# A change to a kernel

A Trainium2 kernel in raw Bass. Each change is traced through the code before it is run; then its result is given, and at the end why.

## The inputs

The reference program's inputs, by name, type and shape:

~~~text
x: float32 [4, 512, 128]
ctx_1024: float32 [4, 77, 128]
L0_xattn_Wq: float32 [128, 128]
L0_xattn_bq: float32 [128]
L0_xattn_Wk: float32 [128, 128]
L0_xattn_bk: float32 [128]
L0_xattn_Wv: float32 [128, 128]
L0_xattn_bv: float32 [128]
L0_xattn_Wo: float32 [128, 128]
L0_xattn_bo: float32 [128]
L0_ffn_w_router: float32 [8, 128]
L0_ffn_Wg: float32 [8, 256, 128]
L0_ffn_Wu: float32 [8, 256, 128]
L0_ffn_Wd: float32 [8, 128, 256]
L0_ffn_sg: float32 [256, 128]
L0_ffn_su: float32 [256, 128]
L0_ffn_sd: float32 [128, 256]
L1_attn_W_qkv: float32 [384, 128]
L1_xattn_ln_media_w: float32 [128]
L1_xattn_ln_media_b: float32 [128]
L1_xattn_ln_lat_w: float32 [128]
L1_xattn_ln_lat_b: float32 [128]
L1_xattn_Wq: float32 [128, 1024]
L1_xattn_bq: float32 [1024]
L1_xattn_Wkv: float32 [128, 2048]
L1_xattn_bkv: float32 [2048]
L1_xattn_Wout: float32 [1024, 128]
L1_xattn_bout: float32 [128]
L1_ffn_cn_w1: float32 [128, 128]
L1_ffn_cn_b1: float32 [128]
L1_ffn_cn_w2: float32 [128, 64]
L1_ffn_cn_b2: float32 [64]
L1_ffn_cn_w3: float32 [64, 32]
L1_ffn_cn_b3: float32 [32]
L1_ffn_cn_w4: float32 [32, 1]
L1_ffn_cn_b4: float32 [1]
L1_ffn_gc_w1: float32 [128, 64]
L1_ffn_gc_b1: float32 [64]
L1_ffn_gc_w2: float32 [64, 32]
L1_ffn_gc_b2: float32 [32]
L1_ffn_gc_w3: float32 [32, 1]
L1_ffn_gc_b3: float32 [1]
L1_ffn_adaptive_range: float32 [1]
~~~

## The kernel

This version passes the check below. Parts that the changes do not touch are left out, as marked.

~~~python
from contextlib import ExitStack
import concourse.bass as bass
from concourse import mybir
F32 = mybir.dt.float32
F32R = mybir.dt.float32r
U32 = mybir.dt.uint32
ACT = mybir.ActivationFunctionType
ALU = mybir.AluOpType
AX = mybir.AxisListType
P = 128
B, S, D = 4, 512, 128
NT = S // P
TILES = B * NT
CK = 77
NH = 16
DH = D // NH
# ... lines 17 to 23 stand in the diff
KB = (KEYS + P - 1) // P
E, HID = 8, 256
EXPERTS = E + 1
HB = HID // P
# ... lines 28 to 37 left out
SCALE_W = DW ** -0.5
# ... lines 39 to 42 left out
LN = {key: n for n, key in enumerate(LN_KEYS)}
def chunk_rows(c):
    return min(P, NH * CK - P * c)
def chunk_heads(c):
    first = P * c // CK
    return first, (P * c + chunk_rows(c) - 1) // CK - first + 1
# ... lines 49 to 51 left out
        at = CK * h
# ... lines 53 to 58 left out
def between0(tt):
    b, t = divmod(tt, NT)
# ... lines 61 to 82 left out
def early_batch(e_all, after):
    b, rest = divmod(e_all - after - EXPERTS + 1, EXPERTS)
    return b if rest == 0 and 0 <= b < B - 1 else None
def lane_a_tasks():
    t = [("xT", "A", b) for b in range(B)] + [("rb", 0), ("ctxT",)] + [("rb", b) for b in range(1, B)]
    t += [("xT", "B", 0), ("qT0", 0)]
    for tt in range(TILES):
        t += [("pT", tt, g) for g in range(3)]
        for kind, b in between0(tt):
            t += {"cT": [("cT", b)], "x": [("xT", "B", b)], "q": [("qT0", b)], "media": [("mediaT",)], "xC": [("xT", "C", b)]}.get(kind, [])
# ... lines 93 to 95 left out
    t += [("qT", 0), ("qT", 1), ("xT", "D", B - 1)] + [("qkv", B - 1, i) for i in range(NT)] + [("latT", 0), ("qT", 2), ("qT", 3)]
# ... lines 97 to 106 left out
    return {key: n for n, key in enumerate(t)}
def lane_v_tasks():
    t = [("k0",), ("v0",), ("cb0",)] + [("oA", b) for b in range(B)]
    for tt in range(TILES):
        if tt:
            t += [("pv0", tt - 1)]
        for kind, b in between0(tt):
            t += {"y": [("yB", b)], "route": [("router", b)]}.get(kind, [])
# ... lines 115 to 121 left out
    t += [("kv", 0), ("kv", 1)] + [("oD", 0, h) for h in range(2)]
# ... lines 123 to 125 left out
                t += [("back", 0), ("back", 1)]
            t += [("twist", c, b)]
    t += [("back", b) for b in range(B - 2, B)]
    return {key: n for n, key in enumerate(t)}
# ... lines 130 to 137 stand in the diff
def step_tasks(p):
    t = {}
# ... lines 140 to 154 stand in the diff
    if p in LAT_STEPS:
        t.setdefault(9, []).append(("latT", LAT_STEPS[p]))
    return t
def splits(tasks, slot):
# ... lines 159 to 167 stand in the diff
    for p in range(STEPS):
        for slot in range(SLOTS):
            t += step_tasks(p).get(slot, [])
    return {key: n for n, key in enumerate(t + EPILOGUE)}
PJ = proj_tasks()
def decoder(nc, x, ctx, wq0, bq0, wk0, bk0, wv0, bv0, wo0, bo0, w_router, w_g, w_u, w_d, s_g, s_u, s_d, w_qkv,
# ... lines 174 to 176 left out
    with es:
        def sb(name, shape, dt=F32):
            return es.enter_context(nc.sbuf_tensor(name, shape, dt))
        def sem(name):
            return es.enter_context(nc.semaphore(name))
# ... lines 182 to 186 left out
        XT = sb("XT", [P, B, S])
        Y = sb("Y", [P, B, NT, D])
        big_at = nc.sbuf_base
        BIG = sb("BIG", [P, 6656])
# ... lines 191 to 193 left out
        wq1s = sb("wq1s", [P, INNER])
        medt_at = nc.sbuf_base
        MEDT = sb("MEDT", [P, B, KEYS_PAD - S])
# ... lines 197 to 216 left out
        wout1s = sb("wout1s", [P, INNER // P, D])
        b1s = sb("b1s", [P, 3, INNER // P])
# ... lines 219 to 250 left out
        QA = [[sb(f"QA{r}{h}", [P, S], F32R) for h in range(2)] for r in range(3)]
        KA = [[sb(f"KA{r}{h}", [P, KEYS_PAD], F32R) for h in range(2)] for r in range(3)]
        QB = [[sb(f"QB{r}{h}", [P, S], F32R) for h in range(2)] for r in range(3)]
        KBt = [[sb(f"KB{r}{h}", [P, KEYS_PAD], F32R) for h in range(2)] for r in range(3)]
        mxm = sb("mxm", [P, 2, 2, NT])
        mxt = sb("mxt", [P, 2, 2, NT])
        cmx = sb("cmx", [P, 2, 2, NT])
# ... lines 258 to 264 stand in the diff
        wgT, wuT, wdT = (vflat[:, NW * n:NW * n + NW].rearrange("p (k d) -> p k d", d=P) for n in range(3))
        def over(name, at, shape):
            return nc.alloc_sbuf_tensor_at(name, shape, F32R, offset=at)
        UPHI = over("UPHI", reg_at, [P, 2, EXPERTS * HB, P])
        UPLO = over("UPLO", vxa_at, [P, 2, EXPERTS * HB, P])
        XHI = over("XHI", reg_at + 4 * (6400 - 2 * S), [P, 2, S])
        XLO = over("XLO", xt_at, [P, B, S])
        WQHI, WQLO = over("WQHI", big_at + 4 * 5184, [P, INNER]), over("WQLO", wq1_at, [P, INNER])
# ... lines 273 to 278 stand in the diff
        GX = REG[:, 0:1024].rearrange("p (r n) -> p r n", r=2)
        SM = BIG[:, 0:2 * NH * CK].rearrange("p (r n) -> p r n", r=2)
        PT0 = BIG[:, 2560:2560 + 2 * CHUNKS * P].rearrange("p (r c n) -> p r c n", r=2, c=CHUNKS)
# ... lines 282 to 286 left out
        bv1b = BIG[:, 5120:5120 + NHP * P].rearrange("p (c n) -> p c n", c=NHP)
# ... lines 288 to 299 left out
        PX = BIG[:, 0:2048].rearrange("p (r n) -> p r n", r=4)
        RD = BIG[:, 2048:2048 + S]
        OT = REG[:, 0:NHP * S].rearrange("p (c n) -> p c n", c=NHP)
        wkv1s = REG[:, 6400 - 2 * INNER:6400]
# ... lines 304 to 309 left out
        PS = es.enter_context(nc.psum_tensor("PS", [P, 8, 512], F32))
        def bank_a(n):
            return PS[:, 4 + n % 2, :]
        def bank_v(n):
            return PS[:, 6 + n % 2, :]
        x_in = [sem(f"x_in{b}") for b in range(B)]
        ctx_in, w0_in, moe_in, qkv_in, perc_in, cn_in, wkv_in = (sem(n) for n in ("ctx_in", "w0_in", "moe_in", "qkv_in", "perc_in", "cn_in", "wkv_in"))
        consts = sem("consts")
        a_full, a_free, v_full, v_free = (sem(n) for n in ("a_full", "a_free", "v_full", "v_free"))
        var_ready, rstd_ready, x_ready = sem("var_ready"), sem("rstd_ready"), sem("x_ready")
        dve_seq, act_seq = sem("dve_seq"), sem("act_seq")
        sq_ready, ss_ready, rn_ready, diag_ready = (sem(n) for n in ("sq_ready", "ss_ready", "rn_ready", "diag_ready"))
        dots_ready, sim_ready, exp_ready = sem("dots_ready"), sem("sim_ready"), sem("exp_ready")
        xr_ready = sem("xr_ready")
        wide_hi, wide_lo, lathi_ready, latlo_ready, med_ready = (sem(n) for n in ("wide_hi", "wide_lo", "lathi_ready", "latlo_ready", "med_ready"))
        uphi_ready, uplo_ready, xhi_ready, xlo_ready = (sem(n) for n in ("uphi_ready", "uplo_ready", "xhi_ready", "xlo_ready"))
        vbd_in, bv1_ready, setup_done = (sem(n) for n in ("vbd_in", "bv1_ready", "setup_done"))
        s0_ready, s0_sub, p0_ready = (sem(n) for n in ("s0_ready", "s0_sub", "p0_ready"))
        dl_ready, etop_ready = sem("dl_ready"), sem("etop_ready")
        g_ready, u_ready, silu_ready, h_ready = (sem(n) for n in ("g_ready", "u_ready", "silu_ready", "h_ready"))
        vx_ones, sqq_ready, ssq_ready, lnorm_ready, pow_ready, qkn_ready, spe_ready, sp_ready, kvb_ready = (
            sem(n) for n in ("vx_ones", "sqq_ready", "ssq_ready", "lnorm_ready", "pow_ready", "qkn_ready", "spe_ready", "sp_ready", "kvb_ready"))
        pj_full, pj_free, hi_ready, twin_ready = (sem(n) for n in ("pj_full", "pj_free", "hi_ready", "twin_ready"))
        mu_full, mu_free, cm_ready = (sem(n) for n in ("mu_full", "mu_free", "cm_ready"))
# ... lines 334 to 339 stand in the diff
        WIDE = ([(wq1s[:, 512 * n:512 * n + 512], WQHI[:, 512 * n:512 * n + 512], WQLO[:, 512 * n:512 * n + 512]) for n in range(2)]
                + [(MEDT[:], MEDHI[:], MEDLO[:])]
# ... lines 342 to 353 stand in the diff
                sp.dma_start(XS["0"][:, NT * b:NT * b + NT, :], x[b].rearrange("(t p) d -> p t d", p=P)).then_inc(x_in[b], 16)
            sp.dma_start(ctx_sb[:], ctx.rearrange("b k d -> k b d")).then_inc(ctx_in, 16)
            for dst, src in ((wq0s, wq0), (wk0s, wk0), (wv0s, wv0), (wo0s, wo0)):
                sp.dma_start(dst[:], src).then_inc(w0_in, 16)
            for n, src in enumerate((bq0, bk0, bv0)):
# ... lines 359 to 367 left out
            for n, src in enumerate((med_w, med_b, lat_w, lat_b)):
# ... lines 369 to 372 left out
            sp.dma_start(b1s[:, 1, :], bkv1[:, 0:NHP]).then_inc(perc_in, 16)
            sp.dma_start(b1s[:, 2, :], bkv1[:, NHP:2 * NHP]).then_inc(perc_in, 16)
# ... lines 375 to 380 left out
            for n, src in enumerate((cb1_, cb2_, cb3_)):
                sp.dma_start(cnb[0:src.shape[0], n:n + 1], src.rearrange("(p a) -> p a", a=1)).then_inc(cn_in, 16)
            sp.dma_start(cnb[:, 3:4], cb4_.partition_broadcast(P)).then_inc(cn_in, 16)
            for n, src in enumerate((gb1, gb2)):
# ... lines 385 to 393 left out
            for p in range(PAIRS):
                r = p % 3
                sp.wait_ge(pj_free, PJ["c", p] + 1)
                for h in range(2):
                    row = DW * (1 - h)
# ... lines 399 to 405 left out
        def _(pool):
# ... lines 407 to 426 left out
            for n, (fill, off) in enumerate(((1.0, -64), (-1.0, -64), (-1.0, 64), (1.0, 64))):
                cols = twist[:, 32 * n:32 * n + 32]
# ... lines 429 to 431 left out
            def settled(ins):
                setup[0] += 1
                ins.then_inc(setup_done, 1)
                pool.wait_ge(setup_done, setup[0])
# ... lines 436 to 449 left out
            for r in range(3):
                for h in range(2):
                    lo = DW * (1 - h)
                    settled(pool.memset(QB[r][h][lo:lo + DW, :].bitcast(F32), 0.0))
                    settled(pool.memset(KBt[r][h][lo:lo + DW, :].bitcast(F32), 0.0))
            for r in range(3):
                for h in range(2):
                    lo = DW * (1 - h)
# ... lines 458 to 467 left out
            def split_x(b):
                pool.wait_ge(xhi_ready, b + 1)
                pool.wait_ge(v_full, LV["router", b] + 1)
                pool.tensor_tensor(XLO[:, b, :], XT[:, b, :], XHI[:, b % 2, :].bitcast(F32), ALU.subtract).then_inc(xlo_ready, 1)
            def split_w(e):
                pool.wait_ge(uphi_ready, e + 1)
                blocks = slice(HB * e, HB * e + HB)
                pool.tensor_tensor(UPLO[:, :, blocks, :], up_weights[:, :, blocks, :], UPHI[:, :, blocks, :].bitcast(F32),
                                   ALU.subtract).then_inc(uplo_ready, 1)
            def split_wide(n):
                whole, lead, rest = WIDE[n]
                pool.wait_ge(wide_hi, n + 1)
                pool.tensor_tensor(rest, whole, lead.bitcast(F32), ALU.subtract).then_inc(wide_lo, 1)
            def split_lat(b):
                pool.wait_ge(lathi_ready, b + 1)
                pool.tensor_tensor(LATLO[:, b, :], LATT[:, b, :], LATHI[:, b, :].bitcast(F32), ALU.subtract).then_inc(latlo_ready, 1)
# ... lines 484 to 509 left out
            rstd(("D", 0))
            rstd(("lat", 0))
            split_lat(0)
            split_wide(5)
# ... lines 514 to 520 stand in the diff
                for h in range(2):
                    own, other = slice(DW * h, DW * h + DW), slice(DW * (1 - h), DW * (1 - h) + DW)
                    pool.wait_ge(hi_ready, 6 * p + {"Q": 0, "K": 2, "Kt": 4}[kind] + h + 1)
                    if kind == "Q":
                        dst, src = QB[r][h][own, :], QA[r][h][own, :]
                    elif kind == "K":
                        dst, src = KA[r][h][other, 0:S], KA[r][h][own, 0:S]
                    else:
                        dst, src = KA[r][h][other, S:KEYS_PAD], KA[r][h][own, S:KEYS_PAD]
                    pool.tensor_copy(dst, src.bitcast(F32)).then_inc(twin_ready, 1)
                    pool.wait_ge(twin_ready, 6 * p + {"Q": 0, "K": 2, "Kt": 4}[kind] + h + 1)
            def residual1(b):
                pool.wait_ge(x_ready, LN["lat", b] + 1)
                pool.tensor_tensor(xtile("D", b), xtile("D", b), CB1[:].unsqueeze(1).broadcast_to([P, NT, D]), ALU.add).then_inc(xr_ready, 1)
                pool.wait_ge(xr_ready, B + b + 1)
# ... lines 536 to 541 stand in the diff
            pool.wait_ge(v_free, LV["cb1",] + 1)
            residual1(0)
            for p in range(STEPS):
                for slot in range(SLOTS):
# ... lines 546 to 551 stand in the diff
                        elif slot == 4:
                            rstd_alone(("lat", LAT_STEPS[p]))
                        elif slot == 8:
                            residual1(LAT_STEPS[p])
# ... lines 556 to 558 left out
                    if p % NHP == 1 and p > 1 and slot == 7:
                        rstd_alone(("E", p // NHP - 1))
# ... lines 561 to 565 left out
        def _(act):
            def evac(key, dst, rows=P, cols=512, func=ACT.Copy, shape=None, **kw):
                n = LA[key]
                act.wait_ge(a_full, n + 1)
                src = bank_a(n)[0:rows, 0:cols]
# ... lines 571 to 582 left out
            for b in range(B):
                evac(("rb", b), RBv[:, b, :])
                if b == 0:
                    evac(("ctxT",), ctxT[:].rearrange("p b k -> p (b k)"), cols=B * CK)
                for j in range(NT):
                    act.wait_ge(sim_ready, NT * b + j + 1)
                    act.activation(EX[:, b % 2, j, :], EX[:, b % 2, j, :], ACT.Exp,
# ... lines 590 to 594 left out
            def exp0(tt):
                act.wait_ge(s0_sub, tt + 1)
                act.activation(SM[:, tt % 2, :], SM[:, tt % 2, :], ACT.Exp, scale=SCALE_N).then_inc(p0_ready, 1)
            def exp_top(b):
                act.wait_ge(dl_ready, b + 1)
                act.activation(etop[:, b, :], dl[:, b, :], ACT.Exp).then_inc(etop_ready, 1)
            input0(0)
            def split_x(b):
# ... lines 603 to 605 left out
                act.activation(XHI[:, b % 2, :], XT[:, b, :], ACT.Copy).then_inc(xhi_ready, 1)
            def split_w(e):
# ... lines 608 to 610 left out
                act.activation(UPHI[:, :, blocks, :], up_weights[:, :, blocks, :], ACT.Copy).then_inc(uphi_ready, 1)
            queries0(0)
            exp0(0)
            for tt in range(TILES):
# ... lines 615 to 621 left out
                act.activation(PT0[0:chunk_rows(9), tt % 2, 9, :], bank_a(n)[0:chunk_rows(9), P:2 * P], ACT.Copy).then_inc(a_free, 1)
# ... lines 623 to 626 left out
                for kind, b in between0(tt):
# ... lines 628 to 633 left out
                    elif kind == "media":
# ... lines 635 to 638 left out
                        act.activation(MEDT[:, :, CK:CK + 1], MEDT[:, :, CK - 1:CK], ACT.Copy).then_inc(med_ready, 1)
# ... lines 640 to 647 left out
            def qkv(b):
                for t in range(NT):
# ... lines 650 to 653 left out
                    act.activation(VXv[:, b, t, 0:D], bank_a(n)[:, 2 * D:3 * D], ACT.Copy).then_inc(a_free, 1)
# ... lines 655 to 659 left out
            def split_wide(n):
                act.activation(WIDE[n][1], WIDE[n][0], ACT.Copy).then_inc(wide_hi, 1)
            for n in range(B * EXPERTS * HB):
# ... lines 663 to 665 left out
                act.activation(SG[:, n % 4, :], PS[:, n % 2, :], ACT.Silu).then_inc(silu_ready, 1)
# ... lines 667 to 686 left out
            def soft_exp(b):
                act.wait_ge(qkn_ready, b + 1)
                act.activation(QD[:, b], QD[:, b], ACT.Exp).then_inc(spe_ready, 1)
                act.activation(KD[:, b], KD[:, b], ACT.Exp).then_inc(spe_ready, 1)
# ... lines 691 to 694 left out
            def latents(b):
                evac(("latT", b), LATT[:, b, :], func=ACT.Identity, scale=lnw[:, 2:3], bias=lnw[:, 3:4])
                act.wait_ge(a_free, LA["latT", b] + 1)
                act.activation(LATHI[:, b, :], LATT[:, b, :], ACT.Copy).then_inc(lathi_ready, 1)
# ... lines 699 to 704 left out
            evac(("qT", 0), QTD[:, 0, :])
            evac(("qT", 1), QTD[:, 1, :])
# ... lines 707 to 713 left out
            act.activation(SSQ[last], SSQ[last], ACT.Ln, scale=LN_SCALE).then_inc(act_seq, 1)
            act.wait_ge(act_seq, 1)
            act.activation(SSQ[last], SSQ[last], ACT.Exp, scale=-0.5, bias=lnb[:]).then_inc(lnorm_ready, 1)
# ... lines 717 to 719 left out
            def hi(key, h):
                kind, p = key
                r, hp = p % 3, p % NHP
                n = PJ[key]
                own = slice(DW * h, DW * h + DW)
                act.wait_ge(pj_full, n + 1)
                if p >= 3 and kind == "Q" and h == 0:
                    act.wait_ge(sw_ready, SLOTS * (p - 2))
                if kind == "Q":
                    dst, width, bias = QA[r][h][own, :], S, b1s[own, 0, hp:hp + 1]
                elif kind == "K":
                    dst, width, bias = KA[r][h][own, 0:S], S, b1s[own, 1, hp:hp + 1]
# ... lines 732 to 737 stand in the diff
            def head_sums(head):
                h = head % 2
                own, sums = slice(DW * h, DW * h + DW), slice(DW * (1 - h), DW * (1 - h) + DW)
                act.wait_ge(pv_ready, KB * (head + 1))
                if head >= 2:
                    act.wait_ge(on_ready, head - 1)
                act.activation(RD[own, :], PS[sums, 4 + h, :], ACT.Ln).then_inc(ln_ready, 1)
                act.wait_ge(ln_ready, head + 1)
                act.activation(RD[own, :], RD[own, :], ACT.Exp, scale=-1.0).then_inc(rd_ready, 1)
            for key in PROLOGUE:
# ... lines 748 to 753 stand in the diff
                    for b in range(2, B):
                        soft_ln(b)
                elif key[0] == "qT":
                    evac(key, QTD[:, key[1], :])
            for p in range(STEPS):
                tasks = step_tasks(p)
                for slot in range(SLOTS):
                    g = SLOTS * p + slot
                    j = slot % KB
                    rows = min(P, KEYS - P * j)
                    act.wait_ge(sw_ready, g + 1)
# ... lines 765 to 772 stand in the diff
                        lat_lead(LAT_STEPS[p - 1])
            head_sums(2 * PAIRS - 1)
            act.wait_ge(on_ready, 2 * PAIRS)
# ... lines 776 to 778 left out
            global_layers = ((gact1[:], 64, ACT.Gelu, 1.0 / S, gnb[0:64, 0:1]), (gact2[:], 32, ACT.Gelu, 1.0, gnb[0:32, 1:2]),
# ... lines 780 to 782 left out
            for c, group, layer in [(c, group, layer) for c in range(CYCLES) for group in coupling_groups(c) for layer in range(4)]:
                dst, func, scale, bias = layers[layer]
                for b in group:
# ... lines 786 to 789 left out
                    evac(("cn", c, layer, b), dst[:, b, :], func=func, scale=scale, bias=bias)
                if c == 0 and layer < 3:
                    if layer == 2:
                        act.wait_ge(coef_ready, 1)
                    gdst, rows, func, scale, bias = global_layers[layer]
                    evac(("gn", layer), gdst, rows=rows, cols=B, func=func, scale=scale, bias=bias)
        @block.vector
        def _(dve):
# ... lines 798 to 811 left out
            def norm_apply(key, src, dst, rows=P):
                n = LN[key]
                dve.wait_ge(rstd_ready, n + 1)
                for t in range(NT):
                    ins = dve.tensor_scalar(dst[0:rows, t, :], src[0:rows, t, :], mv[0:rows, n, t, 0:1], rs[0:rows, n, t:t + 1],
                                            ALU.subtract, ALU.mult)
# ... lines 818 to 822 left out
            for b in range(B):
                dve.wait_ge(sq_ready, NT * (b + 1))
                cols = slice(NT * b, NT * b + NT)
                dve.tensor_scalar_max(ss[:, cols], ss[:, cols], 1e-37).then_inc(ss_ready, 1)
# ... lines 827 to 830 left out
            def sims(b):
                for j in range(NT):
# ... lines 833 to 839 left out
                    dve.tensor_tensor(EX[:, b % 2, j, :], PS[:, j, :], GX[:, n % 2, :], ALU.mult).then_inc(sim_ready, 1)
            def out_a(b):
                n = LV["oA", b]
                cols = slice(NT * b, NT * b + NT)
# ... lines 844 to 879 left out
            def max_sub(tt):
# ... lines 881 to 887 left out
                dve.tensor_tensor(SM[:, r, :].rearrange("p (a h k) -> p a h k", a=HG, h=HPG), scores,
                                  top0.unsqueeze(3).broadcast_to([P, HG, HPG, CK]), ALU.subtract).then_inc(s0_sub, 1)
# ... lines 890 to 904 left out
            def route(b):
# ... lines 906 to 912 left out
                dve.tensor_tensor(dl[:, b, :], top[:, b, :, 1], top[:, b, :, 0], ALU.subtract).then_inc(dl_ready, 1)
# ... lines 914 to 937 left out
                    norm_apply(("B", tt // NT - 1), Y[:, tt // NT - 1], xtile("B", tt // NT - 1))
# ... lines 939 to 947 left out
            def gate(n):
# ... lines 949 to 953 left out
                dve.tensor_tensor(HX[:, e_all % 3, k, :], PS[:, 2 + n % 2, :], SG[:, n % 4, :], ALU.mult).then_inc(h_ready, 1)
# ... lines 955 to 988 left out
            for e_all in range(B * EXPERTS):
# ... lines 990 to 997 left out
                if e_all == 0:
                    norm_apply(("B", B - 1), Y[:, B - 1], xtile("B", B - 1))
                    combine(B - 2)
                    dve.wait_ge(perc_in, N_PERC)
                    dve.tensor_copy(bv1b, b1s[:, 2, :].unsqueeze(2).broadcast_to([P, NHP, P])).then_inc(bv1_ready, 1)
# ... lines 1003 to 1009 left out
            def gather_kv(b, kv, freed, n):
                dve.tensor_tensor(KVB[:, b, 0:D].rearrange("p (h d) -> p h d", h=NH), kv[:, 0:D].rearrange("p (h d) -> p h d", h=NH),
                                  hmask_s[:].unsqueeze(2).broadcast_to([P, NH, DH]), ALU.mult)
                dve.tensor_scalar_add(kse[:, b:b + 1], kv[:, D:D + 1], KSUM_EPS).then_inc(freed, 1)
# ... lines 1014 to 1030 left out
            def latent_norm(i, b):
# ... lines 1032 to 1034 left out
                elif i == 1:
                    apply_d(("D", b))
                elif i == 2:
# ... lines 1038 to 1041 left out
            for b in range(2):
                n = LV["kv", b]
# ... lines 1044 to 1056 left out
            def lo(key, h):
                kind, p = key
                r, hp = p % 3, p % NHP
                n = PJ[key]
                dve.wait_ge(hi_ready, 6 * p + {"Q": 0, "K": 2, "Kt": 4}[kind] + h + 1)
                rows, other = slice(DW * h, DW * h + DW), slice(DW * (1 - h), DW * (1 - h) + DW)
                if kind == "Q":
                    lead, dst, width, bias = QA[r][h][rows, :], QA[r][h][other, :], S, b1s[rows, 0, hp:hp + 1]
                elif kind == "K":
                    lead, dst, width, bias = KA[r][h][rows, 0:S], KBt[r][h][rows, 0:S], S, b1s[rows, 1, hp:hp + 1]
                else:
                    width = KEYS_PAD - S
                    lead, dst, bias = KA[r][h][rows, S:KEYS_PAD], KBt[r][h][rows, S:KEYS_PAD], b1s[rows, 1, hp:hp + 1]
                ins = dve.scalar_tensor_tensor(dst, PS[rows, 6 + n % 2, 0:width], bias, lead.bitcast(F32), ALU.add, ALU.subtract)
# ... lines 1071 to 1089 stand in the diff
                dve.wait_ge(pj_full, n + 1)
                if p >= 2:
                    dve.wait_ge(c_in[(p - 2) % 3], 32 * ((p - 2) // 3 + 1))
                dve.tensor_scalar_mul(crow[:, p % 2, :], PS[0:2 * NT, 6 + n % 2, 0:P], -1.0).then_inc(pj_free, 1)
            def task(key):
                kind = key[0]
                n = PJ[key]
                if kind == "V":
                    value(key)
                elif kind == "c":
                    c_rows(key)
                elif kind == "kv":
                    dve.wait_ge(pj_full, n + 1)
                    gather_kv(key[1], PS[:, 6 + n % 2, :], pj_free, n)
                elif kind == "oD":
                    _, b, h = key
                    dve.wait_ge(pj_full, n + 1)
                    quotient_d(b, h, PS[:, 6 + n % 2, :]).then_inc(pj_free, 1)
                    dve.wait_ge(pj_free, n + 1)
                elif kind == "latT":
                    dve.wait_ge(pj_full, n + 1)
                    dve.tensor_scalar(LATT[:, key[1], :], PS[:, 6 + n % 2, :], lnw[:, 2:3], lnw[:, 3:4], ALU.mult, ALU.add).then_inc(pj_free, 1)
                else:
                    b = key[1]
                    dve.wait_ge(pj_full, n + 1)
                    dve.wait_ge(xr_ready, B + b + 1)
                    dve.tensor_tensor(Y[:, b], PS[:, 6 + n % 2, :].rearrange("p (t d) -> p t d", t=NT), xtile("D", b), ALU.add).then_inc(pj_free, 1)
            def maxima(p, u):
                h, m = divmod(u, 5)
                g = 10 * p + u
                dve.wait_ge(mu_full, g + 1)
                if m < NT:
                    dve.tensor_reduce(mxm[:, p % 2, h, m:m + 1], PS[:, 2 + g % 2, :], AX.X, ALU.max).then_inc(mu_free, 1)
                else:
                    dve.tensor_reduce(mxt[:, p % 2, h, :], PS[:, 2 + g % 2, 0:NT * (KEYS_PAD - S)].rearrange("p (t k) -> p t k", t=NT),
                                      AX.X, ALU.max).then_inc(mu_free, 1)
                    dve.wait_ge(mu_free, g + 1)
                    dve.tensor_tensor(cmx[:, p % 2, h, :], mxm[:, p % 2, h, :], mxt[:, p % 2, h, :], ALU.max).then_inc(cm_ready, 1)
            def head_out(head):
                p, h = divmod(head, 2)
                b, hp = divmod(p, NHP)
                own = slice(DW * h, DW * h + DW)
                dve.wait_ge(rd_ready, head + 1)
# ... lines 1133 to 1141 stand in the diff
                elif key[0] in ("soft", "qT"):
                    continue
                else:
                    task(key)
# ... lines 1146 to 1154 stand in the diff
                        lo(key, h)
                    if (p, slot) in NORM_STEPS:
                        latent_norm(*NORM_STEPS[p, slot])
                    if p % NHP == 1 and p > 1:
                        b = p // NHP - 1
                        if slot == 7:
                            dve.wait_ge(pj_free, PJ["yE", b] + 1)
                            norm_stats(("E", b), Y[:, b])
                        elif slot == 8:
                            norm_apply(("E", b), Y[:, b], xtile("E", b))
# ... lines 1165 to 1170 stand in the diff
            dve.tensor_scalar_mul(cA[:], ar1[:], 0.3)
            dve.tensor_scalar_mul(cbias[:, 1:2], gnb[:, 2:3], 0.5).then_inc(coef_ready, 1)
            task(EPILOGUE[0])
            dve.wait_ge(pj_free, PJ["yE", B - 1] + 1)
# ... lines 1175 to 1206 left out
        def _(pe):
# ... lines 1208 to 1217 left out
            def mm(dst, lhsT, rhs, start=True, stop=True, **kw):
                return pe.matmul(dst, lhsT, rhs, start=start, stop=stop, **kw)
            def product(dst, a_hi, a_lo, b_hi, b_lo):
                mm(dst, a_hi, b_hi, stop=False)
                mm(dst, a_hi, b_lo, start=False, stop=False)
                return mm(dst, a_lo, b_hi, start=False)
# ... lines 1224 to 1235 left out
            def dots(b):
# ... lines 1237 to 1239 left out
                for j in range(NT):
                    if b:
                        pe.wait_ge(sim_ready, NT * (b - 1) + j + 1)
                    mm(PS[:, j, :], XT[:, b, P * j:P * j + P], XT[:, b, :]).then_inc(dots_ready, 1)
# ... lines 1244 to 1252 left out
            def context0():
# ... lines 1254 to 1263 left out
                pe.wait_ge(setup_done, 1)
# ... lines 1265 to 1354 left out
            def up(e_all):
# ... lines 1356 to 1361 left out
                for k in range(HB):
# ... lines 1363 to 1365 left out
                    product(PS[:, n % 2, :], UPHI[:, 0, HB * e + k, :], UPLO[:, 0, HB * e + k, :], *parts).then_inc(g_ready, 1)
                    if n >= 2:
                        pe.wait_ge(h_ready, n - 1)
                    product(PS[:, 2 + n % 2, :], UPHI[:, 1, HB * e + k, :], UPLO[:, 1, HB * e + k, :], *parts).then_inc(u_ready, 1)
# ... lines 1370 to 1412 left out
            def turn_q(b):
                pe.wait_ge(sp_ready, b + 1)
                lane_a(("qT", b), transposes([QD[:, b, t, :] for t in range(NT)]))
            def sum_kv(b, bank):
                for t in range(NT):
                    ins = mm(bank[:, 0:D + 1], KD[:, b, t, :], VXv[:, b, t, :], start=t == 0, stop=t == NT - 1)
# ... lines 1419 to 1422 left out
            def half_d(b, h, bank):
                for t in range(2):
                    tt = 2 * h + t
                    ins = mm(bank[:, (D + NH) * t:(D + NH) * (t + 1)], QTD[:, b, P * tt:P * tt + P], KVB[:, b, :])
                return ins
            for b in range(2):
                turn_q(b)
                lane_v(("kv", b), lambda bank: sum_kv(b, bank))
            pe.wait_ge(a_free, LA["qT", 0] + 1)
# ... lines 1432 to 1440 left out
            def s_wide(p, slot):
                g = SLOTS * p + slot
                h, j = divmod(slot, KB)
                r, rows = p % 3, min(P, KEYS - P * j)
                if g == 0:
                    pe.wait_ge(setup_done, N_E_OPERANDS)
                    pe.wait_ge(a_free, LA["qT", B - 1] + 1)
# ... lines 1448 to 1454 stand in the diff
            def pv(g):
                p, slot = divmod(g, SLOTS)
                h, j = divmod(slot, KB)
# ... lines 1458 to 1471 stand in the diff
                if u == 0:
                    pe.wait_ge(twin_ready, 6 * (p + 1))
                    pe.wait_ge(pj_free, PJ["Kt", p] + 1)
                if g >= 2:
                    pe.wait_ge(mu_free, g - 1)
                if m < NT:
                    mm(PS[:, 2 + g % 2, :], QA[r][h][:, P * m:P * m + P], KA[r][h][:, 0:S]).then_inc(mu_full, 1)
                else:
                    w = KEYS_PAD - S
                    for t in range(NT):
                        ins = mm(PS[:, 2 + g % 2, w * t:w * t + w], QA[r][h][:, P * t:P * t + P], KA[r][h][:, S:KEYS_PAD])
                    ins.then_inc(mu_full, 1)
            def task(key):
                n = PJ[key]
                if n >= 2:
                    pe.wait_ge(pj_free, n - 1)
                bank = PS[:, 6 + n % 2, :]
                kind = key[0]
                if kind in ("Q", "K", "Kt"):
                    b, hp = divmod(key[1], NHP)
                    pe.wait_ge(latlo_ready, b + 1)
                    cols = slice(P * hp, P * hp + P)
                    if kind == "Q":
                        ins = product(bank, WQHI[:, cols], WQLO[:, cols], LATHI[:, b, :], LATLO[:, b, :])
                    elif kind == "K":
                        ins = product(bank, WKVHI[:, cols], WKVLO[:, cols], LATHI[:, b, :], LATLO[:, b, :])
# ... lines 1498 to 1511 stand in the diff
                    _, b, h = key
                    pe.wait_ge(a_free, LA["qT", b] + 1)
                    pe.wait_ge(kvb_ready, b + 1)
                    ins = half_d(b, h, bank)
                elif kind == "latT":
# ... lines 1517 to 1520 left out
                elif kind == "c":
# ... lines 1522 to 1524 left out
                else:
                    b = key[1]
                    pe.wait_ge(on_ready, 2 * NHP * (b + 1))
                    for t in range(NT):
                        for c in range(NHP):
                            ins = mm(bank[:, P * t:P * t + P], OT[:, c, P * t:P * t + P], wout1s[:, c, :], start=c == 0, stop=c == NHP - 1)
# ... lines 1531 to 1537 stand in the diff
                    turn_q(key[1])
                else:
                    task(key)
            for p in range(STEPS):
# ... lines 1542 to 1555 stand in the diff
            pe.wait_ge(on_ready, 2 * PAIRS)
            for b in range(B - 1):
                input_f(b)
            task(EPILOGUE[0])
            pe.wait_ge(cn_in, N_CN)
            pe.wait_ge(setup_done, N_POOL)
# ... lines 1562 to 1566 left out
            for c, group, layer in [(c, group, layer) for c in range(CYCLES) for group in coupling_groups(c) for layer in range(4)]:
                w, src = layers[layer]
                if c == 0 and layer == 3:
                    pe.wait_ge(pj_free, len(PJ))
                for b in group:
# ... lines 1572 to 1574 left out
                    elif c == 0 and layer == 0:
# ... lines 1576 to 1580 left out
                    lane_a(("cn", c, layer, b), lambda bank: mm(bank, w[:], src[:, b, :]))
                    if layer == 3:
                        lane_v(("twist", c, b), lambda bank: mm(bank, twist[:], FS[:, b, :]))
                if c == 0 and layer < 3:
# ... lines 1585 to 1589 left out
                    lane_a(("gn", layer), lambda bank: mm(bank[0:rows, 0:B], gw[:], gsrc[:]))
# ... lines 1591 to 1601 left out
def kernel(**inputs):
# ... lines 1603 to 1618 left out
    for name in _INS:
# ... lines 1620 to 1622 left out
        args.append(nc.dram_tensor(f"in_{name}", a.shape, mybir.dt.from_np(a.dtype), kind="ExternalInput").ap())
    args.append(nc.dram_tensor("out", (B, S, D), F32, kind="ExternalOutput").ap())
# ... lines 1625 to 1627 left out
~~~

## The check

Each version is built for the chip and then run in the instruction-level simulator with its race detector on. The run must end, and the outputs must be finite and agree with the reference within bounds. A version can fail by a data race, a semaphore race, a deadlock, NaN or inf, wrong values, a read of memory that it has not written, or a refusal by the build. The simulator fills memory that was never written with NaN and refuses most reads of bytes that still belong to an earlier tile.

## Change 1, to the kernel above

~~~diff
--- before.py
+++ after.py
@@ -17,7 +17,7 @@
 DW = 64
 INNER = NH * DW
 NHP = NH // 2
-HALF = NHP // 2
+QUARTERS = NHP // 2
 PAIRS = B * NHP
 KEYS = S + CK
 KEYS_PAD = KEYS + 1
@@ -130,8 +130,17 @@
 LA, LV = lane_a_tasks(), lane_v_tasks()
 SLOTS = 2 * KB
 STEPS = PAIRS
+LAG = 2
 HEAD_SLOTS = {2: 1, 7: 0}
-MAX_UNITS = {0: [0], 1: [1, 2], 2: [3, 4], 3: [5, 6], 4: [7], 5: [8, 9]}
+MAX_UNITS = {0: [2], 1: [3], 2: [4], 3: [5], 4: [6], 5: [7, 8], 6: [9], 8: [0], 9: [1]}
+LEAD_ON_VECTOR = (2, 3, 7, 8)
+def max_units(p, slot):
+    first = p + 2 if slot > 7 else p + 1
+    return [(first, u) for u in MAX_UNITS.get(slot, []) if first < PAIRS]
+def leads(g):
+    p, slot = divmod(g, SLOTS)
+    on_vector = len(LEAD_ON_VECTOR) * p + sum(s <= slot for s in LEAD_ON_VECTOR)
+    return g + 1 - on_vector, on_vector
 OD_STEPS = {(0, 8): (1, 0), (0, 9): (1, 1), (2, 9): (2, 0), (3, 9): (2, 1), (5, 9): (3, 0), (6, 9): (3, 1)}
 LAT_STEPS = {1: 1, 4: 2, 7: 3}
 NORM_STEPS = {(p, slot): (i, b) for p, b in LAT_STEPS.items() for i, slot in enumerate((1, 3, 4, 6))}
@@ -140,15 +149,14 @@
     if p + 2 < PAIRS:
         t[0], t[3], t[5] = [("Q", p + 2)], [("K", p + 2)], [("Kt", p + 2)]
     if p + 1 < PAIRS:
-        t[6] = [("c", p + 1)]
+        t[7] = [("c", p + 1)]
     b, hp = divmod(p, NHP)
-    half, step = divmod(hp, HALF)
-    if b + half < B:
-        for slot, j in ((2, 2 * step), (7, 2 * step + 1)):
-            if j < KB:
-                t[slot] = [("V", b + half, 2 * j + 1 - half)]
+    ahead = p // 2 + 1
+    if ahead < B * QUARTERS:
+        for j, slot in ((0, 2), (1, 7), (2, 8)) if p % 2 == 0 else ((3, 2), (4, 7)):
+            t.setdefault(slot, []).append(("V", ahead, j))
     if b and hp == 0:
-        t[6].append(("yE", b - 1))
+        t[8].append(("yE", b - 1))
     for slot in range(8, SLOTS):
         if (p, slot) in OD_STEPS:
             t.setdefault(slot, []).append(("oD",) + OD_STEPS[p, slot])
@@ -159,9 +167,9 @@
     now = [(key, 0) for key in tasks.get(slot, []) if key[0] in ("Q", "K", "Kt")]
     return ([(key, 1) for key in tasks.get(slot - 1, []) if key[0] in ("Q", "K")] + now
             + [(key, 1) for key, _ in now if key[0] == "Kt"])
-PROLOGUE = ([("Q", 0), ("K", 0), ("Kt", 0), ("soft",), ("V", 0, 0), ("max", 0), ("max", 1), ("V", 0, 2), ("max", 2), ("max", 3),
-             ("V", 0, 4), ("max", 4), ("max", 5), ("V", 0, 6), ("max", 6), ("max", 7), ("V", 0, 8), ("max", 8), ("max", 9),
-             ("qT", 2), ("c", 0), ("kv", 2), ("Q", 1), ("qT", 3), ("K", 1), ("kv", 3), ("Kt", 1)])
+PROLOGUE = ([("Q", 0), ("K", 0), ("Kt", 0), ("soft",), ("V", 0, 0), ("max", 0, 0), ("max", 0, 1), ("V", 0, 1), ("max", 0, 2), ("max", 0, 3),
+             ("V", 0, 2), ("max", 0, 4), ("max", 0, 5), ("V", 0, 3), ("max", 0, 6), ("max", 0, 7), ("V", 0, 4), ("max", 0, 8), ("max", 0, 9),
+             ("qT", 2), ("c", 0), ("kv", 2), ("Q", 1), ("qT", 3), ("K", 1), ("kv", 3), ("Kt", 1), ("max", 1, 0), ("max", 1, 1)])
 EPILOGUE = [("yE", B - 1)]
 def proj_tasks():
     t = [key for key in PROLOGUE if key[0] not in ("max", "soft", "qT")]
@@ -258,7 +266,6 @@
         crow = sb("crow", [2 * NT, 2, P])
         vxa_at = nc.sbuf_base
         VXA = sb("VXA", [P, 2 * KB * NH * (DW + 1)])
-        VX = VXA[:, 0:KB * NHP * 3 * DW].rearrange("p (j c n d) -> p j c n d", j=KB, c=NHP, n=3)
         NW = HB * EXPERTS * D
         vflat = VXA[:, :]
         up_weights = vflat[:, 0:2 * NW].rearrange("p (a k d) -> p a k d", a=2, d=P)
@@ -273,6 +280,8 @@
         MEDHI, MEDLO = over("MEDHI", big_at + 4 * 6208, [P, B, KEYS_PAD - S]), over("MEDLO", medt_at, [P, B, KEYS_PAD - S])
         WKVHI, WKVLO = over("WKVHI", big_at + 4 * 3072, [P, 2 * INNER]), over("WKVLO", reg_at + 4 * (6400 - 2 * INNER), [P, 2 * INNER])
         LATHI, LATLO = over("LATHI", x_odd_at, [P, B, S]), over("LATLO", xt_at, [P, B, S])
+        VHI, VLO = (over(name, vxa_at + 4 * 2 * KB * 2 * 3 * DW * n, [P, 2, KB, 2, 3, DW]) for n, name in enumerate(("VHI", "VLO")))
+        PHI, PLO = over("PHI", vxa_at + 4 * 2 * 2 * KB * 2 * 3 * DW, [P, 4, S]), over("PLO", big_at, [P, 4, S])
         DG = Y[:].rearrange("p b t d -> p b (t d)")
         RBv = BIG[:, 0:2048].rearrange("p (b n) -> p b n", b=B)
         EX = BIG[:, 2048:6144].rearrange("p (r t n) -> p r t n", r=2, t=NT)
@@ -334,6 +343,7 @@
         c_in = [sem(f"c_in{r}") for r in range(3)]
         sw_ready, pw_ready, pv_ready, on_ready = (sem(n) for n in ("sw_ready", "pw_ready", "pv_ready", "on_ready"))
         ln_ready, rd_ready = sem("ln_ready"), sem("rd_ready")
+        vhi_ready, lead_act, lead_dve, rest_ready = (sem(n) for n in ("vhi_ready", "lead_act", "lead_dve", "rest_ready"))
         gs_ready, coef_ready, state_ready, out_sem = (sem(n) for n in ("gs_ready", "coef_ready", "state_ready", "out_sem"))
         block = es.enter_context(nc.Block())
         N_W0, N_MOE, N_QKV, N_PERC, N_CN = 16 * 8, 16 * 6, 16 * 2, 16 * 10, 16 * 15
@@ -342,12 +352,12 @@
                 + [(wkv1s[:, 512 * n:512 * n + 512], WKVHI[:, 512 * n:512 * n + 512], WKVLO[:, 512 * n:512 * n + 512]) for n in range(4)])
         N_CONST = 20
         N_VBD = 16 * len(value_pieces())
-        N_POOL = 22
-        N_E_OPERANDS = 20
+        N_POOL = 23
+        N_E_OPERANDS = 21
         def xtile(k, b):
             return XS[k][:, NT * b:NT * b + NT, :]
-        def value_and_ones(j, hp, h, rows):
-            return VX[0:rows, j, hp, h:h + 2, :].rearrange("p n d -> p (n d)")
+        def with_sums(values, j, p, h, rows):
+            return values[0:rows, p // 2 % 2, j, p % 2, h:h + 2, :].rearrange("p n d -> p (n d)")
         @block.sync
         def _(sp):
             for b in range(B):
@@ -514,7 +524,8 @@
             split_wide(6)
             pool.wait_ge(v_full, LV["down", B - 1, E] + 1)
             pool.wait_ge(v_full, LV["kv", 1] + 1)
-            settled(pool.memset(VX[:, :, :, 1, :], 1.0))
+            for values, fill in ((VHI, 1.0), (VLO, 0.0)):
+                settled(pool.memset(values[:, :, :, :, 1, :].rearrange("p r j c d -> p (r j c) d").bitcast(F32), fill))
             def twins(key):
                 kind, p = key
                 r = p % 3
@@ -536,6 +547,16 @@
             def rstd_alone(key):
                 rstd(key)
                 pool.wait_ge(rstd_ready, LN[key] + 1)
+            def rest(g):
+                p, slot = divmod(g, SLOTS)
+                rows = min(P, KEYS - P * (slot % KB))
+                pool.wait_ge(pw_ready, g + 1)
+                if slot in LEAD_ON_VECTOR:
+                    pool.wait_ge(lead_dve, leads(g)[1])
+                else:
+                    pool.wait_ge(lead_act, leads(g)[0])
+                pool.tensor_tensor(PLO[0:rows, g % 4, :], PX[0:rows, g % 4, :], PHI[0:rows, g % 4, :].bitcast(F32), ALU.subtract).then_inc(rest_ready, 1)
+                pool.wait_ge(rest_ready, g + 1)
             for key in PROLOGUE:
                 if key[0] in ("Q", "K", "Kt"):
                     twins(key)
@@ -546,6 +567,7 @@
                     for key in step_tasks(p).get(slot, []):
                         if key[0] in ("Q", "K", "Kt"):
                             twins(key)
+                    rest(SLOTS * p + slot)
                     if p in LAT_STEPS:
                         if slot == 1:
                             rstd_alone(("D", LAT_STEPS[p]))
@@ -732,6 +754,17 @@
                 else:
                     dst, width, bias = KA[r][h][own, S:KEYS_PAD], KEYS_PAD - S, b1s[own, 1, hp:hp + 1]
                 act.activation(dst, PS[own, 6 + n % 2, 0:width], ACT.Identity, bias=bias).then_inc(hi_ready, 1)
+            def value_lead(key):
+                _, ahead, j = key
+                n = PJ[key]
+                rows = min(P, KEYS - P * j)
+                if ahead == 0 and j == 0:
+                    act.wait_ge(setup_done, N_E_OPERANDS)
+                if ahead >= 2 and j == 0:
+                    act.wait_ge(pv_ready, SLOTS * 2 * (ahead - 1))
+                act.wait_ge(pj_full, n + 1)
+                act.activation(VHI[0:rows, ahead % 2, j, :, 0:3:2, :],
+                               PS[0:rows, 6 + n % 2, 0:4 * DW].rearrange("p (c n d) -> p c n d", c=2, n=2), ACT.Copy).then_inc(vhi_ready, 1)
             def lat_lead(b):
                 act.wait_ge(pj_free, PJ["latT", b] + 1)
                 act.activation(LATHI[:, b, :], LATT[:, b, :], ACT.Copy).then_inc(lathi_ready, 1)
@@ -748,6 +781,8 @@
                 if key[0] in ("Q", "K", "Kt"):
                     for h in range(2):
                         hi(key, h)
+                elif key[0] == "V":
+                    value_lead(key)
                 elif key[0] == "soft":
                     for b in range(2, B):
                         soft_exp(b)
@@ -765,8 +800,13 @@
                     if g >= 4:
                         act.wait_ge(pv_ready, g - 3)
                     act.activation(PX[0:rows, g % 4, :], PS[0:rows, g % 2, :], ACT.Exp, scale=SCALE_W).then_inc(pw_ready, 1)
+                    if slot not in LEAD_ON_VECTOR:
+                        act.activation(PHI[0:rows, g % 4, :], PS[0:rows, g % 2, :], ACT.Exp, scale=SCALE_W).then_inc(lead_act, 1)
                     for key, h in splits(tasks, slot):
                         hi(key, h)
+                    for key in tasks.get(slot, []):
+                        if key[0] == "V":
+                            value_lead(key)
                     if slot in HEAD_SLOTS and 2 * p - HEAD_SLOTS[slot] >= 0:
                         head_sums(2 * p - HEAD_SLOTS[slot])
                     if slot == 1 and p - 1 in LAT_STEPS:
@@ -1071,19 +1111,13 @@
                 if h == 1:
                     ins.then_inc(pj_free, 1)
             def value(key):
-                _, b, u = key
+                _, ahead, j = key
                 n = PJ[key]
-                j, half = divmod(u, 2)
                 rows = min(P, KEYS - P * j)
-                if b == 0 and u == 0:
-                    dve.wait_ge(setup_done, N_E_OPERANDS)
-                if b and u == 0:
-                    dve.wait_ge(pv_ready, SLOTS * (NHP * b - NHP // 2))
-                if b and u == 1:
-                    dve.wait_ge(pv_ready, SLOTS * NHP * b)
-                dve.wait_ge(pj_full, n + 1)
-                dve.tensor_copy(VX[0:rows, j, HALF * half:HALF * half + HALF, 0:3:2, :],
-                                PS[0:rows, 6 + n % 2, :].rearrange("p (c n d) -> p c n d", c=HALF, n=2)).then_inc(pj_free, 1)
+                dve.wait_ge(vhi_ready, KB * ahead + j + 1)
+                dve.tensor_tensor(VLO[0:rows, ahead % 2, j, :, 0:3:2, :],
+                                  PS[0:rows, 6 + n % 2, 0:4 * DW].rearrange("p (c n d) -> p c n d", c=2, n=2),
+                                  VHI[0:rows, ahead % 2, j, :, 0:3:2, :].bitcast(F32), ALU.subtract).then_inc(pj_free, 1)
             def c_rows(key):
                 p = key[1]
                 n = PJ[key]
@@ -1133,9 +1167,13 @@
                 if b and hp == 0:
                     dve.wait_ge(pj_full, PJ["yE", b - 1] + 1)
                 dve.tensor_tensor(OT[own, hp, :], PS[own, 4 + h, :], RD[own, :], ALU.mult).then_inc(on_ready, 1)
+            def lead(g):
+                rows = min(P, KEYS - P * (g % KB))
+                dve.wait_ge(pw_ready, g + 1)
+                dve.tensor_copy(PHI[0:rows, g % 4, :], PX[0:rows, g % 4, :]).then_inc(lead_dve, 1)
             for key in PROLOGUE:
                 if key[0] == "max":
-                    maxima(0, key[1])
+                    maxima(*key[1:])
                 elif key[0] in ("Q", "K", "Kt"):
                     for h in range(2):
                         lo(key, h)
@@ -1146,9 +1184,8 @@
             for p in range(STEPS):
                 tasks = step_tasks(p)
                 for slot in range(SLOTS):
-                    if p + 1 < PAIRS:
-                        for u in MAX_UNITS.get(slot, []):
-                            maxima(p + 1, u)
+                    for unit in max_units(p, slot):
+                        maxima(*unit)
                     if slot - 1 in HEAD_SLOTS and 2 * p - HEAD_SLOTS[slot - 1] >= 0:
                         head_out(2 * p - HEAD_SLOTS[slot - 1])
                     for key, h in splits(tasks, slot - 1):
@@ -1165,6 +1202,8 @@
                     for key in tasks.get(slot, []):
                         if key[0] not in ("Q", "K", "Kt"):
                             task(key)
+                    if slot in LEAD_ON_VECTOR:
+                        lead(SLOTS * p + slot)
             head_out(2 * PAIRS - 1)
             dve.wait_ge(cn_in, N_CN)
             dve.tensor_scalar_mul(cbias[:, 0:1], cnb[:, 3:4], 0.5)
@@ -1448,7 +1487,10 @@
                 if slot == 0:
                     pe.wait_ge(c_in[r], 32 * (p // 3 + 1))
                 if g >= 2:
-                    pe.wait_ge(pw_ready, g - 1)
+                    if (slot - 2) % SLOTS in LEAD_ON_VECTOR:
+                        pe.wait_ge(pw_ready, g - 1)
+                    else:
+                        pe.wait_ge(lead_act, leads(g - 2)[0])
                 dst = PS[0:rows, g % 2, :]
                 mm(dst, KA[r][h][:, P * j:P * j + rows], QA[r][h][:], stop=False)
                 mm(dst, KBt[r][h][:, P * j:P * j + rows], QB[r][h][:], start=False).then_inc(sw_ready, 1)
@@ -1458,14 +1500,20 @@
                 b, hp = divmod(p, NHP)
                 head = 2 * p + h
                 rows = min(P, KEYS - P * j)
-                pe.wait_ge(pw_ready, g + 1)
+                if slot in LEAD_ON_VECTOR:
+                    pe.wait_ge(lead_dve, leads(g)[1])
+                else:
+                    pe.wait_ge(lead_act, leads(g)[0])
                 if j == 0 and head >= 2:
                     pe.wait_ge(on_ready, head - 1)
-                if j == 0 and h == 0 and hp == 0:
-                    pe.wait_ge(pj_free, PJ["V", b, 2 * KB - 2] + 1)
-                if j == 0 and h == 0 and hp == HALF:
-                    pe.wait_ge(pj_free, PJ["V", b, 2 * KB - 1] + 1)
-                mm(PS[:, 4 + h, :], value_and_ones(j, hp, h, rows), PX[0:rows, g % 4, :], start=j == 0, stop=j == KB - 1).then_inc(pv_ready, 1)
+                if j == 0 and h == 0 and p % 2 == 0:
+                    pe.wait_ge(pj_free, PJ["V", p // 2, KB - 1] + 1)
+                v_hi, v_lo = (with_sums(values, j, p, h, rows) for values in (VHI, VLO))
+                p_hi, p_lo = PHI[0:rows, g % 4, :], PLO[0:rows, g % 4, :]
+                mm(PS[:, 4 + h, :], v_lo, p_hi, start=j == 0, stop=False)
+                mm(PS[:, 4 + h, :], v_hi, p_hi, start=False, stop=False)
+                pe.wait_ge(rest_ready, g + 1)
+                mm(PS[:, 4 + h, :], v_hi, p_lo, start=False, stop=j == KB - 1).then_inc(pv_ready, 1)
             def max_unit(p, u):
                 h, m = divmod(u, 5)
                 g, r = 10 * p + u, p % 3
@@ -1498,14 +1546,14 @@
                     else:
                         ins = product(bank[:, 0:KEYS_PAD - S], WKVHI[:, cols], WKVLO[:, cols], MEDHI[:, b, :], MEDLO[:, b, :])
                 elif kind == "V":
-                    _, b, u = key
+                    _, ahead, j = key
+                    b, quarter = divmod(ahead, QUARTERS)
                     pe.wait_ge(latlo_ready, b + 1)
                     pe.wait_ge(wide_lo, 7)
-                    j, half = divmod(u, 2)
-                    cols = slice(INNER + 512 * half, INNER + 512 * half + 512)
+                    cols = slice(INNER + 4 * DW * quarter, INNER + 4 * DW * quarter + 4 * DW)
                     rows = min(P, KEYS - P * j)
                     hi, lo = (LATHI[:, b, P * j:P * j + P], LATLO[:, b, P * j:P * j + P]) if j < NT else (MEDHI[:, b, 0:CK], MEDLO[:, b, 0:CK])
-                    ins = product(bank[0:rows, :], hi, lo, WKVHI[:, cols], WKVLO[:, cols])
+                    ins = product(bank[0:rows, 0:4 * DW], hi, lo, WKVHI[:, cols], WKVLO[:, cols])
                 elif kind == "kv":
                     ins = sum_kv(key[1], bank)
                 elif kind == "oD":
@@ -1531,7 +1579,7 @@
                 ins.then_inc(pj_full, 1)
             for key in PROLOGUE:
                 if key[0] == "max":
-                    max_unit(0, key[1])
+                    max_unit(*key[1:])
                 elif key[0] == "soft":
                     continue
                 elif key[0] == "qT":
@@ -1542,14 +1590,14 @@
                 tasks = step_tasks(p)
                 for slot in range(SLOTS):
                     s_wide(p, slot)
-                    if p + 1 < PAIRS:
-                        for u in MAX_UNITS.get(slot, []):
-                            max_unit(p + 1, u)
-                    if SLOTS * p + slot:
-                        pv(SLOTS * p + slot - 1)
+                    for unit in max_units(p, slot):
+                        max_unit(*unit)
+                    if SLOTS * p + slot >= LAG:
+                        pv(SLOTS * p + slot - LAG)
                     for key in tasks.get(slot, []):
                         task(key)
-            pv(SLOTS * STEPS - 1)
+            for late in range(LAG):
+                pv(SLOTS * STEPS - LAG + late)
             def input_f(b):
                 pe.wait_ge(x_ready, LN["E", b] + 1)
                 lane_a(("xT", "F", b), transposes(tiles_of(xtile("E", b))))
~~~

### Trace

1. The diff in order.
 - `HALF` becomes `QUARTERS` = 4. New `LAG = 2`, `MAX_UNITS`, `LEAD_ON_VECTOR`, `max_units`, `leads`.
 - `step_tasks`: `c` moves to slot 7, V goes to slots 2, 7, 8 in groups of two pairs, `yE` moves to slot 8. `PROLOGUE` gains `("max",1,0)` and `("max",1,1)`.
 - Memory: `VX` goes; `VHI`, `VLO`, `PHI` lie over `VXA`, `PLO` over `BIG`.
 - Four semaphores: `vhi_ready`, `lead_act`, `lead_dve`, `rest_ready`. `N_POOL` 23, `N_E_OPERANDS` 21.
 - Pool: two memsets, `rest(g)`. ACT: `value_lead`, a second Exp into `PHI`. DVE: `value` subtracts, `lead` copies. PE: new waits in `s_wide`, three matmuls in `pv`, V of 256 columns, `pv` two slots late.

2. Space. `VXA` holds 2·5·16·65 = 10400 floats. `VHI` is 2·5·2·3·64 = 3840 floats at 0, `VLO` at 3840, and `PHI` at 7680 with 2048 floats ends at 9728. All fit. `PLO` covers `BIG` 0:2048, exactly `PX`, so `rest` works in place with identical patterns; `RD` starts at 2048. Are floats 7680:9728 shared with a hidden view? The printed views end at 6912. The left-out definitions cannot be judged. A reader such as `sum_kv` is ahead of `s_wide(0)` on PE, and the first `PHI` write waits for `sw_ready` 1. This remains a residual risk.

3. Setup count. One memset became two, so 20→21 and 22→23. ACT waits for 21 before `V,0,0`. DVE follows through `vhi_ready`. The memset view takes index 1 of the n axis; r, j, c have steps 1920, 384, 192 and merge into 20×64. Ones in `VHI` and zeros in `VLO` give sums of p_hi + p_lo. The values occupy n = 0 and 2, and `with_sums` takes `h:h+2`: h=0 gives v then ones, h=1 gives ones then v. That agrees with `own` and `sums` in `head_sums`.

4. V indices. `ahead = p//2+1`: p=0 gives (1,0),(1,1),(1,2), p=1 gives (1,3),(1,4), used at p=2. The last is p=29, ahead 15; p=30 gives 16 and stops. Columns: ahead 5 is b=1, quarter 1, columns 1024+256, which is hp 2 and 3; pair 10 reads ring 5%2=1 and c=0. Correct. `vhi_ready` is 5·ahead+j+1, matching the ACT order. `t[8].append` for `yE` at p=8,16,24: p is even and ahead is 5, 9, 13, so slot 8 already exists.

5. Ring reuse of V. At p=4, ahead=3 overwrites group 1 (pairs 2, 3). ACT waits for `pv_ready` 10·2·2=40, which covers pv(0..39). pv(39) is issued in PE slot 1 of step 4, before the V task at slot 2. Ordered and reachable. The V bank is read by ACT, then by DVE after `vhi_ready`, so the two never meet in the bank; `pj_free` comes from DVE. `pv` waits for `PJ["V", p//2, 4]+1` on even p, which covers both halves.

6. Does `s_wide` overwrite a bank that the second Exp still reads? `leads(g)`: g=0 gives (1,0); g=2 gives (2,1); g=9 gives (6,4); g=10 gives (7,4). For g=2, slot 0 is on ACT: wait `lead_act` 1. For g=4, slot 2 is on DVE: wait `pw_ready` 3. For g=11, (1-2)%10=9, leads(9)=6. For g=319, g-2 is slot 7, so `pw_ready` 318. Where the lead is on ACT, the first Exp precedes it on that engine, whose queue the Trainium skill gives as strict FIFO. The PSUM page warns about two engines in one bank; the write waits for the last read.

7. `PX`/`PHI`/`PLO`, slot g%4. ACT at g waits for `pv_ready` g-3, meaning pv(g-4), whose increment is on the third matmul after the `rest_ready` wait. So PE and Pool reads of the old slot are over. DVE `lead` waits for `pw_ready` g+1, behind that same wait. Pool waits for `pw_ready` and for the lead, so DVE has finished reading `PX` before `PLO` replaces it. PE reads `PHI` after the lead and `PLO` after `rest_ready`. For j=4 every access uses 77 rows. Closed.

8. Legality. Pool touches SBUF only. DVE `value` has one PSUM input and three free dims (2,2,64), and one SBUF input. Matmul output is 512 fp32, one bank; lhsT and rhs are both F32R. `start=j == 0` is on the first of the three matmuls, `stop` on the last. Writers of F32R round, as `hi` and `lo` do elsewhere.

9. Max units. The order is prologue (0,0..9),(1,0),(1,1); step 0 slots 0..6 gives (1,2..9), slots 8, 9 give (2,0),(2,1). At step 30 first=32 is dropped at slots 8, 9. PE and DVE use one list. (p+2,0) at slot 8 needs twins of p+2, made by Pool at slots 0, 3, 5, and `pj_free` of Kt, given at DVE slot 6. `mxm[p%2]` was consumed on DVE at step p-1 slot 6. `c` at slot 7 follows unit 9 at slot 6.

10. Can Pool stall PE? Pool slot 0 twins wait for ACT slot 1 (`hi` h=1). ACT slot 1 needs s_wide(1) and pv(10p-3). PE slots 0 and 1 issue pv(10p-2) and pv(10p-1), whose rests are done. PE first needs rest(10p) in slot 2. Twins at slot 3 wait for ACT slot 4, reached after PE slot 3's pv(1) with rest(1) done; pv(2) needs rest(2), also earlier in Pool's order; rest(3) is needed in slot 5. With `LAG` 2 there is no cycle.

11. Can `yE` at slot 8 lock with `head_out`? At p=8, DVE slot 8 runs `head_out(16)`, which waits for `pj_full` of yE. PE slot 8 order is s_wide, max (10,0), pv(86), V(5,2), yE. V needs `c` freed, yE needs V(5,1) freed, both at DVE slot 7. yE also needs `on_ready` 16: head 15 leaves at DVE slot 3. Pool's rest(86) needs only ACT. All are reachable before DVE's wait, so this closes.

12. Head timing. `head_sums(2p-1)` at ACT slot 2 needs `pv_ready` 10p, issued PE slot 1. `head_sums(2p)` at slot 7 needs 10p+5, issued slot 6. pv(10p+5) at slot 7 needs head 2p-1 out, DVE slot 3. The tail issues pv(318), pv(319), so `pv_ready` reaches 320.

13. Projection lane. In slot 7, `c` waits for K freed (DVE slot 5), V for Kt freed (slot 6). In slot 3, K waits for Q freed (slot 2). DVE frees in PJ order. Norm steps: `rest(1)` precedes `rstd` D on Pool; DVE slot 3 needs that rstd, and rest(2) needs only DVE slot 2. At p%8=1, rest(7) needs DVE slot 7, whose stats come before its lead; slot 8 applies afterwards. No cycle.

14. Prologue. ACT `V,0,0` waits for setup after `soft`; Pool's memsets wait for `down` and `kv 1`, both issued before PE's prologue. DVE V waits for ACT in the same list order. PE (1,0) needs `twin_ready` 12, from Pool's prologue loop.

15. Weighing. Counts, rings and waits close, and no fault was met. The riskiest new access is the in-place `PLO` write over `PX`; it is closed by `pool.wait_ge(lead_dve, leads(g)[1])` and by ACT's `pv_ready` wait. The remaining doubt is a hidden view in `VXA` above 7680. The forecast is a pass.

Verdict before the run: it passes the check (chance of passing: 85 in 100).

### Result

The version passed the check. It also gave the right result on a Trainium2 chip.

## Why change 1 passed

A near version failed with a data race:

~~~text
RaceCondition: Serialization hazard (Pool instruction with Q7 core 4 writing SBUF partitions 64-79 then Pool instruction with Q7 core 0 writing SBUF partitions 64-79): the earlier instruction is Pool instruction #112 and engine Pool is only synchronized with Pool instructions through #111 when the current instruction issues; two Q7 cores both reading, or both writing, the same 16 SBUF partitions at the same time can corrupt data and hang the Pool engine (seen on trn2 hardware). Make the Pool engine wait for the earlier instruction's completion before it issues the current one.
Earlier instruction:
[cut]
~~~

From that version to this one:

~~~diff
--- before.py
+++ after.py
@@ -557,4 +557,5 @@
                     pool.wait_ge(lead_act, leads(g)[0])
                 pool.tensor_tensor(PLO[0:rows, g % 4, :], PX[0:rows, g % 4, :], PHI[0:rows, g % 4, :].bitcast(F32), ALU.subtract).then_inc(rest_ready, 1)
+                pool.wait_ge(rest_ready, g + 1)
             for key in PROLOGUE:
                 if key[0] in ("Q", "K", "Kt"):
~~~

The easiest place to break is the boundary between two Pool compute instructions. `rest(g)` starts its operand at partition 0 and covers 128 rows when j < 4, so core 4 writes partitions 64-79 of `PLO`. A twin copy whose destination starts at partition 64, for example `KA[r][h][other, 0:S]` with h = 0, gives those partitions to core 0.

The deciding rule comes from the message: two Q7 cores must not both read, or both write, the same 16 partitions at once, so Pool must wait for the earlier completion. The GPSIMD page supports part of this: consecutive Pool instructions are no barrier between cores. `pool.wait_ge(rest_ready, g + 1)` after the subtraction supplies that wait. The twins already end on `twin_ready`, which covers the other direction.

The near version differs only by lacking that wait, and its run reports core 4 then core 0 writing 64-79, synchronized only through the instruction before #112. The message as printed names no buffers; the pair is likely `rest(2)` and the K twin of pair 2 for h = 0 in slot 3 of step 0. That twin waits for `hi_ready` 15, an ACT count that does not depend on `rest(2)`.

This version passed, and gave the right result on the chip.

The trace in hindsight. The pass rested mainly on steps 5, 6, 7 and 10: the V ring wait of 40, the `leads` counts, the four-slot reuse and the two-slot lag, all of which recount correctly. The trace never asked about overlap between Pool's own instructions. Step 15 names the `PLO` write but closes it with the DVE and ACT waits, not with `pool.wait_ge(rest_ready, g + 1)`. Steps 13 and 14 lean partly on left-out lines (parts of `latent_norm`, and the PE code that issues `down`), and step 8's "round, as `hi` and `lo` do elsewhere" is a guess. The pass settles, for this check, step 2's doubt about a hidden view above 7680.

To carry over. When a change adds a Pool compute instruction beside others whose operands start at a different partition, map the Q7 cores from each start partition and check that Pool waits for the earlier completion before the next one issues.
